# A change to a kernel

A Trainium2 kernel in raw Bass. Each change is traced through the code before it is run; then its result is given, and at the end why.

## The inputs

From the reference program:

~~~python
kernel_name = 'mk_xattn_ffn_d4_seqx_r4_c5ddf2'
~~~

The reference program's inputs, by name, type and shape:

~~~text
x: float32 [8, 256, 256]
ctx_768: float32 [8, 256, 192]
L0_xattn_Wv: float32 [128, 256]
L0_xattn_bv: float32 [128]
L0_xattn_Wt: float32 [128, 192]
L0_xattn_bt: float32 [128]
L0_ffn_shared_up: float32 [2, 128, 256]
L0_ffn_shared_down: float32 [2, 256, 128]
L0_ffn_routed_up: float32 [16, 128, 256]
L0_ffn_routed_down: float32 [16, 256, 128]
L0_ffn_router_w: float32 [16, 256]
L1_xattn_Wq: float32 [256, 1024]
L1_xattn_Wk: float32 [192, 1024]
L1_xattn_Wv: float32 [192, 1024]
L1_xattn_Wo: float32 [1024, 256]
L1_xattn_bo: float32 [256]
L1_ffn_w_gate: float32 [1024, 256]
L1_ffn_w_up: float32 [1024, 256]
L1_ffn_w_down: float32 [256, 1024]
L2_xattn_Wq: float32 [256, 512]
L2_xattn_Wk: float32 [192, 512]
L2_xattn_Wv: float32 [192, 512]
L2_xattn_Wo: float32 [512, 256]
L2_xattn_bo: float32 [256]
L2_ffn_Wv: float32 [256, 256]
L2_ffn_bv: float32 [256]
L2_ffn_Wg: float32 [8, 256]
L2_ffn_bg: float32 [8]
L2_ffn_Wp: float32 [8, 8, 256]
L2_ffn_alpha: float32 []
L2_ffn_g_r: float32 [8]
L2_ffn_b_r: float32 [8]
L2_ffn_g_c: float32 [8]
L2_ffn_b_c: float32 [8]
L2_ffn_W1: float32 [8, 32, 256]
L2_ffn_b1: float32 [8, 32]
L2_ffn_W2: float32 [8, 256, 32]
L2_ffn_b2: float32 [8, 256]
L3_xattn_W_d2v: float32 [256, 192]
L3_xattn_b_d2v: float32 [256]
L3_xattn_W_img: float32 [256, 256]
L3_xattn_b_img: float32 [256]
L3_xattn_W_txt: float32 [256, 256]
L3_xattn_b_txt: float32 [256]
L3_xattn_W_att0: float32 [128, 256]
L3_xattn_b_att0: float32 [128]
L3_xattn_W_att1: float32 [128, 256]
L3_xattn_b_att1: float32 [128]
L3_xattn_W_f1: float32 [1024, 512]
L3_xattn_b_f1: float32 [1024]
L3_xattn_W_f2: float32 [256, 1024]
L3_xattn_b_f2: float32 [256]
L3_ffn_Wr: float32 [256, 8]
L3_ffn_br: float32 [8]
L3_ffn_W1: float32 [8, 256, 1024]
L3_ffn_b1: float32 [8, 1024]
L3_ffn_W2: float32 [8, 1024, 256]
L3_ffn_b2: float32 [8, 256]
~~~

## The kernel

This version passes the check below. Parts that the changes do not touch are left out, as marked.

~~~python
import concourse.bass as bass
from concourse import mybir
from concourse.alu_op_type import AluOpType as ALU
from contextlib import ExitStack
F32 = mybir.dt.float32
BF16 = mybir.dt.bfloat16
F32R = mybir.dt.float32r
I32 = mybir.dt.int32
ACT = mybir.ActivationFunctionType
AX = mybir.AxisListType.X
ds = bass.ds
P = 128
D = 256
KD = D // P
# ... lines 15 to 17 left out
NT = T // P
CH = 512
NC = T // CH
TPC = CH // P
# ... lines 22 to 32 left out
        self.sem, self.n, self.loop = sem, 0, None
# ... lines 34 to 44 left out
    def step(self, eng, ins):
        self.mark(ins)
        self.wait(eng)
# ... lines 48 to 53 left out
        outer, K.sem = K.sem, take
        emit(K)
        K.sem = outer
# ... lines 57 to 70 left out
    K.x_in = [K.sem(f"start_x{c}") for c in range(NC)]
# ... lines 72 to 74 left out
        def _(sp):
            for c in range(NC):
                sp.dma_start(K.X[:, c * TPC:(c + 1) * TPC, :], rows[:, c * TPC:(c + 1) * TPC, :]).then_inc(K.x_in[c], 16)
        @block.vector
        def _(dve):
            dve.memset(K.zero[:], 0.0)
            dve.memset(K.blank[:], 0.0).then_inc(blank0, 1)
            dve.wait_ge(blank0, 1)
            dve.memset(K.blank[:, D:D + 1].bitcast(I32), ABSENT)
        @block.gpsimd
        def _(pool):
            pool.memset(K.ident[:], 0.0).then_inc(id0, 1)
            pool.memset(K.ones[:], 1.0)
            pool.memset(K.round[:], ROUND)
            pool.wait_ge(id0, 1)
            pool.affine_select(out=K.ident[:], in_=K.ident[:], compare_op=ALU.not_equal, fill=1.0, base=0,
                               pattern=[[-1, P]], channel_multiplier=1).then_inc(id0, 1)
            pool.wait_ge(id0, 2)
            pool.tensor_copy(K.identb[:], K.ident[:])
# ... lines 94 to 97 left out
        def _(sp):
            sp.dma_start(K.a["out"].rearrange("b (h p) d -> p (b h) d", p=P), K.X[:]).then_inc(stored, 16)
            sp.wait_ge(stored, 16)
# ... lines 101 to 104 left out
        self.K = K
        small = ctx.enter_context(K.nc.sbuf_tensor(f"{name}_small", [P, 6, NT], F32))
        self.mean2, self.dif, self.var, self.std, self.rstd, self.nmr = (small[:, i, :] for i in range(6))
        self.counted, self.coef_ok, self.std_ok = (K.sem(f"{name}_{x}") for x in ("stats", "coef", "std"))
    def vector(self, dve, have_stats):
        K, o = self.K, self.K.dve_order
# ... lines 111 to 128 left out
    def factors(self, t):
        return self.rstd[:, ds(t, 1)], self.nmr[:, ds(t, 1)]
def layernorm(K, name, load=None, keep=None, have_stats=False, maxima=None, constants=None):
    nc, X, XT, bank = K.nc, K.X, K.XT, K.bank
# ... lines 133 to 135 left out
        norm = Normaliser(K, name, ctx)
        xn = ctx.enter_context(nc.sbuf_tensor(name + "_xn", [P, U, G, D], F32))
        xn_ready, t_done, t_read, kept = (K.sem(f"{name}_{x}") for x in ("xn", "tdone", "tread", "kept"))
# ... lines 139 to 145 left out
                def _(sp):
                    load(sp)
            if constants:
                @block.gpsimd
                def _(pool):
                    constants(pool)
            if keep is not None:
                @block.gpsimd
                def _(pool):
                    def body(g, u):
                        pool.wait_ge(xn_ready, G * (g + 1))
                        pool.tensor_copy(keep[:, ds(g * G, G), :], xn[:, u, :, :]).then_inc(kept, 1)
                    groups(pool, body)
# ... lines 159 to 195 left out
            def _(pe):
                def body(g, u):
                    pe.wait_ge(xn_ready, G * (g + 1))
                    pe.wait_ge(t_read, KD * g)
                    for k in range(KD):
                        for j in range(G):
                            last = pe.transpose(bank[u * KD + k][:, j * P:(j + 1) * P], xn[:, u, j, k * P:(k + 1) * P], K.ident[:])
                        last.then_inc(t_done, 1)
                groups(pe, body)
# ... lines 205 to 213 left out
        self.K, self.first, self.last, self.raw = K, first, last, raw
# ... lines 215 to 217 left out
        self.loaded = {i: K.sem(f"{name}_loaded{i}") for i in range(first, last)}
# ... lines 219 to 223 left out
        lo, hi = piece * self.PIECE, (piece + 1) * self.PIECE
# ... lines 225 to 229 left out
        return sum(len(self.parts(p)) for p in range(pieces))
# ... lines 231 to 245 left out
        lo, hi = self.span(i)
        act.activation(self.q[:, lo:hi], self.raw[:, lo:hi], ACT.Abs, accum_out=sums[:, i:i + 1]).then_inc(summed, 1)
    def low(self, pool, piece):
        for i, lo, hi in self.parts(piece):
# ... lines 250 to 252 left out
        for i, lo, hi in self.parts(piece):
# ... lines 254 to 260 left out
    def step(self, pool, n):
        piece = n // 3
        if n % 3 == 0:
            self.low(pool, piece)
        elif n % 3 == 1:
            self.compare_high(pool, piece)
        else:
            self.combine(pool, piece)
# ... lines 269 to 276 left out
    nc, a, X, XT, CT, bank, ternary = K.nc, K.a, K.X, K.XT, K.CT, K.bank, K.ternary
# ... lines 278 to 280 left out
        def sb(n, shape, dt=F32):
            return ctx.enter_context(nc.sbuf_tensor("l0x_" + n, shape, dt))
        wv, wt, bv, bt = sb("wv", [P, KD, HV]), sb("wt", [P, 2, HV]), sb("bv", [P, 1]), sb("bt", [P, 1])
        vT, tT, sq = sb("vT", [P, 2, CH]), sb("tT", [P, 2, CH]), sb("sq", [P, 2, 2, CH])
        norm, rn = sb("norm", [P, 2, 2 * TPC]), sb("rn", [P, 2, 2 * TPC])
# ... lines 286 to 288 left out
        loaded = K.sem("l0x_loaded")
        xn, small, share = sb("xn", [P, 2, TPC, D]), sb("small", [P, 6, NT]), sb("share", [P, NW])
        mean2, dif, var, std, rstd, nmr = (small[:, n, :] for n in range(6))
        HALF = NT // 2
        var_ok, std_ok, xn_ok, t_done, t_read, share_ok = (K.sem("l0x_" + n) for n in ("var", "std", "xn", "tdone", "tread", "share"))
# ... lines 294 to 297 left out
            def _(sp):
                load_rows(sp, wv, a["L0_xattn_WvT"], loaded)
                load_rows(sp, wt, a["L0_xattn_WtT"], loaded)
                sp.dma_start(bv[:], a["L0_xattn_bv"].rearrange("(p a) -> p a", a=1)).then_inc(loaded, 16)
                sp.dma_start(bt[:], a["L0_xattn_bt"].rearrange("(p a) -> p a", a=1)).then_inc(loaded, 16)
                load_rows(sp, CT, a["ctxT"], K.ctx_loaded)
                sp.dma_start(CT[HALF_C:P, 1, :], a["ctxT"][P:DC, :]).then_inc(K.ctx_loaded, 16)
                ternary.load(sp)
                back.load(sp)
            @block.gpsimd
            def _(pool):
                for i, (_, rows, cols) in enumerate(TERNARY):
                    last = pool.memset(share[:, i:i + 1], 1.0 / (rows * cols))
                last.then_inc(share_ok, 1)
# ... lines 312 to 442 left out
                def factors(h):
                    w = slice(h * HALF, (h + 1) * HALF)
                    dve.wait_ge(std_ok, h + 1)
                    o.step(dve, dve.reciprocal(rstd[:, w], std[:, w]))
                    o.step(dve, dve.scalar_tensor_tensor(nmr[:, w], mean2[:, w], -0.5, rstd[:, w], ALU.mult, ALU.mult))
                def normalise(c):
                    if c >= 2:
                        dve.wait_ge(t_done, KD * (c - 1))
                    for j in range(TPC):
                        t = c * TPC + j
                        dve.tensor_scalar(xn[:, c % 2, j, :], X[:, t, :], rstd[:, t:t + 1], nmr[:, t:t + 1], ALU.mult, ALU.add).then_inc(xn_ok, 1)
# ... lines 454 to 512 left out
    nc, a, X, XT, bank, ternary = K.nc, K.a, K.X, K.XT, K.bank, K.ternary
    NS, ER, TOP = 2, 16, 4
    E = NS + ER
# ... lines 516 to 519 left out
        def sb(n, shape, dt=F32):
            return ctx.enter_context(nc.sbuf_tensor("l0f_" + n, shape, dt))
        wr, gates = sb("wr", [P, KD, ER]), sb("gates", [P, NT, E])
        XH, XL = sb("xh", [P, KD, T], F32R), sb("xl", [P, KD, T], F32R)
        xn = sb("xn", [P, 2, TPC, D])
        lg, vals, top, rep = sb("lg", [P, NT, ER]), sb("vals", [P, NT, W]), sb("top", [P, NT, 8]), sb("rep", [P, NT, W])
        ex, mask, mx, sm = sb("ex", [P, NT, ER]), sb("mask", [P, NT, ER]), sb("mx", [P, NT, 1]), sb("sm", [P, NT, 1])
        wu, wd = [sb(f"wu{s}", [P, D]) for s in range(2)], [sb(f"wd{s}", [P, D]) for s in range(2)]
        wu_r = [[sb(f"wu{part}{s}", [P, D], F32R) for part in ("hi", "lo")] for s in range(2)]
        wd_r = [[sb(f"wd{part}{s}", [P, D], F32R) for part in ("hi", "lo")] for s in range(2)]
        h, h_hi, h_lo = sb("h", [P, 2, CH]), sb("hhi", [P, 2, CH], F32R), sb("hlo", [P, 2, CH], F32R)
        norm = Normaliser(K, "l0f_ln", ctx)
        back = TernaryWeights(K, ctx, "l0f_back", FRONT_TERNARY, len(TERNARY), K.raw[:, 0:6144])
        xn_ok, t_done, t_read, x_hi, x_lo, logits, sh, xp, ones_ok, wr_in = (
            K.sem("l0f_" + n) for n in ("xn", "tdone", "tread", "xhi", "xlo", "logits", "shifted", "exp", "ones", "wrin"))
        up_done, gelu_done, hi_done, lo_done, y_done, added, w_hi, w_ok = (
            K.sem("l0f_" + n) for n in ("updone", "gelu", "hi", "lo", "ydone", "added", "whi", "wok"))
        loaded = [K.sem(f"l0f_loaded{s}") for s in range(2)]
# ... lines 538 to 688 left out
                def normalise(c):
                    if c >= 2:
                        dve.wait_ge(t_done, KD * (c - 1))
                    for j in range(TPC):
                        rstd, nmr = norm.factors(c * TPC + j)
                        dve.tensor_scalar(xn[:, c % 2, j, :], X[:, c * TPC + j, :], rstd, nmr, ALU.mult, ALU.add).then_inc(xn_ok, 1)
                def rest(n):
                    c = n % NC
                    dve.wait_ge(hi_done, n + 1)
                    if n >= 2:
                        dve.wait_ge(y_done, n - 1)
                    dve.tensor_tensor(h_lo[:, c % 2, :], h[:, c % 2, :], h_hi[:, c % 2, :].bitcast(F32), ALU.subtract).then_inc(lo_done, 1)
# ... lines 701 to 749 left out
def load_attention_weights(K, eng, name, free=None):
    long, H = ATTENTION[name]
    n = 0
    for i, (w, part) in enumerate(zip(attention_raw(K, H), ("Wq", "Wk", "Wv", "Wo"))):
# ... lines 754 to 761 left out
    K.raw_needed[name] = K.raw_count
# ... lines 763 to 765 left out
    LOADED = 16 * 5
    def __init__(self, K, ctx):
        def sb(n, shape, dt=F32):
            return ctx.enter_context(K.nc.sbuf_tensor("view_" + n, shape, dt))
        self.K = K
        self.x = K.raw[:, 4096:8192].rearrange("p (k t) -> p k t", k=KD)
        self.q, self.lift = sb("q", [P, KD, T], BF16), sb("lift", [P, 2, KD, CH])
        self.weights, self.bias = sb("w", [P, TERNARY_AT[8] - TERNARY_AT[3]], BF16), sb("bias", [P, 6])
        self.staged = [sb(f"staged{i}", [P, CH]) for i in range(2)]
        self.item, self.part, self.wide, self.s, self.inv = sb("item", [P, 3]), sb("part", [P, 2, 2 * NC]), sb("wide", [P, 3]), sb("s", [P, 3]), sb("inv", [P, 3])
        self.row, self.top, self.scale = sb("row", [1, 3, P]), sb("top", [1, 3]), sb("scale", [P, 4])
        self.loaded, self.item_ok, self.top_ok, self.s_ok, self.inv_ok, self.scale_ok, self.lifted, self.quantised, self.part_ok = (
            K.sem("view_" + n) for n in ("loaded", "item", "top", "s", "inv", "scale", "lifted", "quantised", "part"))
# ... lines 779 to 785 left out
        for n, lo, hi in (("d2v", 0, 2), ("img", 2, 4), ("att0", 4, 5), ("att1", 5, 6)):
# ... lines 787 to 789 left out
        cols = TERNARY[i][2]
# ... lines 791 to 797 left out
        lo, hi, w = ((0, 1, 3), (1, 2, 4), (2, 4, 6))[g]
        dve.tensor_scalar(self.scale[:, lo:hi], self.K.wscale[:, w:w + hi - lo], self.s[:, one], None, ALU.mult).then_inc(self.scale_ok, 1)
def cross_attention(K, name, have_stats, ctx_max=None, following=None, vision=None):
    nc, a, X, CT, bank = K.nc, K.a, K.X, K.CT, K.bank
# ... lines 802 to 809 left out
    with ExitStack() as ctx:
        def sb(n, shape, dt=F32):
            return ctx.enter_context(nc.sbuf_tensor(f"{name}_{n}", shape, dt))
        wq, wk, wv, wo = ([sb(n + part, [P, kt, cols], F32R) for part in ("hi", "lo")]
                          for n, kt, cols in (("wq", KD, HD), ("wk", 2, HD), ("wv", 2, HD), ("wo", HP, D)))
        raw_q, raw_k, raw_v, raw_o = attention_raw(K, H)
        bo = sb("bo", [P, D])
        norm = Normaliser(K, name, ctx)
# ... lines 818 to 820 left out
        xn = [flat[:, 3072 + s * 512:3584 + s * 512].rearrange("p (t d) -> p t d", t=QT) for s in range(2)]
        xhi, xlo = ([sb(f"{n}{s}", [P, KD, S], F32R) for s in range(2)] for n in ("xhi", "xlo"))
# ... lines 823 to 828 left out
        w_hi, wqk_lo, wv_lo, wo_lo, w_zero, bo_ok, split_done = (
            K.sem(f"{name}_{x}") for x in ("whi", "wqklo", "wvlo", "wolo", "wzero", "bo", "split"))
        xn_ok, xlo_ok, c_hi, c_ok, unit_done, unit_read = (
            K.sem(f"{name}_{x}") for x in ("xn", "xlo", "chi", "c", "unitdone", "unitread"))
        s_done = [K.sem(f"{name}_sdone{i}") for i in range(2)]
        pv_done = [K.sem(f"{name}_pvdone{i}") for i in range(2)]
        max_done, exp_done, rs_ok, norm_ok, t_done, pt_ok = (
            K.sem(f"{name}_{x}") for x in ("maxdone", "expdone", "rs", "normed", "tdone", "pt"))
        o_hi, o_lo, y_done, x_bo, x_added = (K.sem(f"{name}_{x}") for x in ("ohi", "olo", "ydone", "xbo", "xadded"))
# ... lines 838 to 858 left out
        before = {}
# ... lines 860 to 865 left out
        with nc.Block() as block:
# ... lines 867 to 1006 left out
            def _(act):
# ... lines 1008 to 1012 left out
                def copy(u):
# ... lines 1014 to 1027 left out
                    elif kind == "w":
# ... lines 1029 to 1035 left out
                        elif g == 1:
                            for b in range(2):
                                last = act.activation(view.x[:, half, c * CH + b * S:c * CH + (b + 1) * S], place[u][:, b * S:(b + 1) * S], ACT.Identity,
                                                      bias=view.bias[:, 2 + half:3 + half], scale=view.scale[:, 1:2], accum_out=K.avg[:, half, 2 * c + b:2 * c + b + 1])
# ... lines 1040 to 1091 left out
            def _(dve):
# ... lines 1093 to 1095 left out
                def normalise(b):
                    if b >= 2:
                        dve.wait_ge(unit_done, number["x", b - 2] + 1)
                    for j in range(QT):
                        rstd, nmr = norm.factors(b * QT + j)
                        dve.tensor_scalar(xn[b % 2][:, j, :], X[:, b * QT + j, :], rstd, nmr, ALU.mult, ALU.add).then_inc(xn_ok, 1)
                def low_x(b):
                    dve.wait_ge(unit_read, number["x", b] + 1)
                    dve.tensor_tensor(xlo[b % 2][:], place["x", b][:].rearrange("p (a s) -> p a s", a=2), xhi[b % 2][:].bitcast(F32),
                                      ALU.subtract).then_inc(xlo_ok, 1)
# ... lines 1106 to 1196 left out
            def _(pool):
# ... lines 1198 to 1215 left out
                def bias(b):
# ... lines 1217 to 1260 left out
def l1_ffn(K):
    nc, a, X, bank = K.nc, K.a, K.X, K.bank
    N, G = 1024, TPC
    KN = N // P
    with ExitStack() as ctx:
        def sb(n, shape, dt=F32):
            return ctx.enter_context(nc.sbuf_tensor("l1f_" + n, shape, dt))
        q = sb("q", [P, TERNARY_AT[3]], BF16)
        qg, qu, qd = (q[:, TERNARY_AT[i]:TERNARY_AT[i + 1]].rearrange("p (k n) -> p k n", n=TERNARY[i][2]) for i in range(3))
        norm = Normaliser(K, "l1f_ln", ctx)
        xn, xq, XQ = sb("xn", [P, 2, G, D]), sb("xq", [P, 2, G, D]), sb("xq_t", [P, KD, T], BF16)
        inv, scl, sg, su = sb("inv", [P, NT]), sb("scl", [P, NT]), sb("sg", [P, NT]), sb("su", [P, NT])
        g, h, hq, hT = sb("g", [P, 2, N]), sb("h", [P, 2, N]), sb("hq", [P, 2, N]), sb("hT", [P, 2, KN, P], BF16)
        amax, hscl, down = sb("amax", [P, NT]), sb("hscl", [P, NT]), sb("down", [P, NT])
        minus = sb("minus", [P, 1])
        loaded, const, xn_ok, x_max, x_scl, xq_ok, x_turned, xT_ok, factors = (
            K.sem("l1f_" + n) for n in ("loaded", "const", "xn", "xmax", "xscl", "xq", "xturned", "xt", "factors"))
        gate_done, up_done, gate_ok, h_ok, hscl_ok, lifted, turned, hT_ok, y_done, added, down_ok = (
            K.sem("l1f_" + n) for n in ("gate", "up", "gateok", "hok", "hscl", "lifted", "turned", "htok", "ydone", "added", "down"))
        gb, ub, tb, yb, xb = bank[0:2], bank[2:4], bank[4:6], bank[6], bank[7]
        with nc.Block() as block:
            @block.sync
            def _(sp):
                sp.dma_start(q[:], K.qweights[:, 0:TERNARY_AT[3]]).then_inc(loaded, 16)
                sp.wait_ge(loaded, 16)
            @block.gpsimd
            def _(pool):
                def normalise(c):
                    if c >= 2:
                        pool.wait_ge(xq_ok, G * (c - 1))
                        pool.wait_ge(x_max, c - 1)
                    for j in range(G):
                        rstd, nmr = norm.factors(c * G + j)
                        pool.tensor_scalar(xn[:, c % 2, j, :], X[:, c * G + j, :], rstd, nmr, ALU.mult, ALU.add).then_inc(xn_ok, 1)
# ... lines 1295 to 1367 left out
            def _(act):
# ... lines 1369 to 1372 left out
                def silu(t, half):
# ... lines 1374 to 1378 left out
                def lift_hidden(t):
# ... lines 1380 to 1382 left out
                    act.activation(hq[:, t % 2, :], h[:, t % 2, :], ACT.Identity, bias=K.round[:], scale=hscl[:, t:t + 1]).then_inc(lifted, 1)
                def copy_turned(t):
                    if t >= 2:
                        act.wait_ge(y_done, t - 1)
                    for half in range(2):
                        act.wait_ge(turned, 2 * t + half + 1)
                        act.activation(hT[:, t % 2, half * TPC:(half + 1) * TPC, :].rearrange("p i n -> p (i n)"), tb[half][:],
                                       ACT.Identity, bias=minus[:]).then_inc(hT_ok, 1)
# ... lines 1391 to 1408 left out
            def _(dve):
                o = K.dve_order
                def row_scales(c):
                    w = slice(c * G, (c + 1) * G)
                    dve.wait_ge(xn_ok, G * (c + 1))
                    dve.tensor_reduce(inv[:, w], xn[:, c % 2, :, :], AX, ALU.max, apply_absolute_value=True).then_inc(x_max, 1)
# ... lines 1415 to 1417 left out
                    dve.tensor_scalar(sg[:, w], inv[:, w], K.wscale[:, 0:1], None, ALU.mult).then_inc(factors, 1)
                    dve.tensor_scalar(su[:, w], inv[:, w], K.wscale[:, 1:2], None, ALU.mult).then_inc(factors, 1)
                def hidden(t):
                    dve.wait_ge(up_done, t + 1)
                    dve.wait_ge(factors, 2 * (t // G + 1))
                    if t >= 2:
                        dve.wait_ge(lifted, t - 1)
                    for half in range(2):
                        w = slice(half * CH, (half + 1) * CH)
                        dve.wait_ge(gate_ok, 2 * t + half + 1)
                        dve.scalar_tensor_tensor(h[:, t % 2, w], ub[half][:], su[:, t:t + 1], g[:, t % 2, w], ALU.mult, ALU.mult).then_inc(h_ok, 1)
                    if t >= 2:
                        add_output(t - 2)
                    dve.wait_ge(h_ok, 2 * (t + 1))
# ... lines 1432 to 1436 left out
                def add_output(t):
                    dve.wait_ge(y_done, t + 1)
                    dve.wait_ge(down_ok, t + 1)
                    dve.scalar_tensor_tensor(X[:, t, :], yb[:, 0:D], down[:, t:t + 1], X[:, t, :], ALU.mult, ALU.add).then_inc(added, 1)
# ... lines 1441 to 1460 left out
def l2_ffn(K):
    nc, a, X, XT, bank = K.nc, K.a, K.X, K.XT, K.bank
    E, INNER, PROJ, TOP = 8, 32, 8, 2
    NH = E * INNER
    N1 = E + NH + E * PROJ
    W = E + 8 - TOP
    HALVES = 2
    TH, CPH = NT // HALVES, NC // HALVES
    with ExitStack() as ctx:
        def sb(n, shape, dt=F32):
# ... lines 1471 to 1489 stand in the diff
            def _(sp):
                n = load_rows(sp, wv, a["L2_ffn_WvT"], loaded) + load_rows(sp, w1, a["L2_ffn_W1cat"], loaded)
                n += load_rows(sp, w2, a["L2_ffn_W2cat"], loaded)
                small = [(bv[:], a["L2_ffn_bv"]), (b1[:, 0:E + NH], a["L2_ffn_b1cat"].partition_broadcast(P)), (b2[:], a["L2_ffn_b2"]),
                         (alpha[:], a["L2_ffn_alpha"].partition_broadcast(P)),
                         (gb[:].rearrange("p a b e -> p (a b e)"), a["L2_ffn_gb"].partition_broadcast(P))]
                for dst, src in small:
                    sp.dma_start(dst, src).then_inc(loaded, 16)
                assert n + 16 * len(small) == LOADED
# ... lines 1499 to 1534 stand in the diff
                        for j in range(TPC):
                            last = pe.transpose(bank[6 + k][:, j * P:(j + 1) * P], hid[:, c * TPC + j, k * P:(k + 1) * P], K.ident[:])
# ... lines 1537 to 1562 stand in the diff
                    if c + 1 < NC:
                        turn_hidden(c + 1)
                    outputs(c, 1)
# ... lines 1566 to 1578 stand in the diff
                def root_var(h):
                    act.wait_ge(var_ok, h + 1)
                    act.activation(var[:], var[:], ACT.Sqrt).then_inc(std_ok, 1)
                def exp_silu(h):
                    act.wait_ge(sh, h + 1)
                    act.activation(ex[:], ex[:], ACT.Exp).then_inc(xp, 1)
                    w = slice(h * TH, (h + 1) * TH)
                    act.activation(hid[:, w, :], r[:, w, E:E + NH], ACT.Silu).then_inc(silu, 1)
                def copy_turned(c):
# ... lines 1588 to 1596 stand in the diff
                act.wait_ge(loaded, LOADED)
                copy_v(0)
# ... lines 1599 to 1616 stand in the diff
                bc, b8 = [P, 2, TH, E], [P, 2 * TH, E]
                zf, zcf = z[:].rearrange("p a t e -> p (a t) e"), zc[:].rearrange("p a t e -> p (a t) e")
                def normalise(c):
                    if c >= 2:
                        dve.wait_ge(t_done, KD * (c - 1))
# ... lines 1622 to 1627 stand in the diff
                        dve.wait_ge(s_done, t + 1)
                        dve.tensor_tensor(r[:, t, :], bank[2 + t % 2][:, 0:N1], b1[:], ALU.add).then_inc(r_ok, 1)
                def choose(h):
                    w = slice(h * TH, (h + 1) * TH)
                    dve.wait_ge(r_ok, TH * (h + 1))
                    pv = r[:, w, E + NH:N1]
                    o.step(dve, dve.tensor_tensor(pv2[:], pv, pv, ALU.mult))
# ... lines 1635 to 1639 left out
                    o.step(dve, dve.tensor_tensor(zcf, zf, mean[:].unsqueeze(2).to_broadcast(b8), ALU.subtract))
# ... lines 1641 to 1645 left out
                    o.step(dve, dve.tensor_tensor(zcf, zcf, var[:].unsqueeze(2).to_broadcast(b8), ALU.mult))
                    o.step(dve, dve.tensor_tensor(zc[:], zc[:], gb[:, 0, :, :].unsqueeze(2).to_broadcast(bc), ALU.mult))
                    o.step(dve, dve.tensor_tensor(zc[:], zc[:], gb[:, 1, :, :].unsqueeze(2).to_broadcast(bc), ALU.add))
                    dve.wait_ge(sg, 1)
                    o.step(dve, dve.scalar_tensor_tensor(vals[:, :, 0:E], zc[:, 1, :, :], alpha[:], zc[:, 0, :, :], ALU.mult, ALU.add))
                    select_top(K, dve, o, vals, top, rep, mask[:], E, TOP)
                    dve.tensor_tensor(ex[:], vals[:, :, 0:E], top[:, :, 0:1].to_broadcast([P, TH, E]), ALU.subtract).then_inc(sh, 1)
                def weigh(h):
                    w = slice(h * TH, (h + 1) * TH)
                    dve.wait_ge(xp, h + 1)
# ... lines 1656 to 1665 stand in the diff
                        xt = X[:, c * TPC + j, :]
                        dve.tensor_tensor(xt, xt, bank[4 + j // 2][:, (j % 2) * D:(j % 2 + 1) * D], ALU.add).then_inc(added, 1)
                    for j in range(TPC):
                        dve.wait_ge(added, TPC * c + j + 1)
                        token_stats(K, dve, c * TPC + j)
                o.mark(dve.memset(vals[:, :, E:W], NEG))
                o.mark(dve.memset(b1[:, E + NH:N1], 0.0))
                norm.vector(dve, K.first < 5)
# ... lines 1674 to 1692 stand in the diff
    n_p = sum(len(parts) for parts, _ in items)
    work = [(x, q, i) for i, (parts, _) in enumerate(items) for x, q in parts]
    with ExitStack() as ctx:
        def sb(n, shape, dt=F32):
            return ctx.enter_context(nc.sbuf_tensor(f"{name}_{n}", shape, dt))
        part_max, item_max = sb("pmax", [P, n_p]) if maxima is None else maxima, sb("imax", [P, n_i])
        top, inv = sb("top", [n_i, 1]), sb("inv", [P, n_i]) if inverse is None else inverse
        maxed, turned, topped, spread, inv_ok, scaled = (K.sem(f"{name}_{x}") for x in ("maxed", "turned", "topped", "spread", "inv", "scaled"))
        with nc.Block() as block:
            @block.vector
            def _(dve):
                o = K.dve_order
                if maxima is None:
                    o.step(dve, dve.memset(part_max[:], 0.0))
                    n = 0
                    for parts, _ in items:
                        for x, q in parts:
# ... lines 1710 to 1713 left out
                for i, (parts, _) in enumerate(items):
# ... lines 1715 to 1734 left out
            def _(pe):
                pe.wait_ge(maxed, n_i)
                pe.transpose(K.bank[0][0:n_i, 0:P], item_max[:], K.ident[:]).then_inc(turned, 1)
                pe.wait_ge(topped, 1)
                pe.matmul(K.bank[1][:, 0:n_i], top[:].to_broadcast([n_i, P]), K.ident[0:n_i, 0:n_i], start=True, stop=True).then_inc(spread, 1)
            @block.scalar
            def _(act):
                act.wait_ge(inv_ok, n_i)
                for x, q, i in work[:-1]:
                    p = x.shape[0]
                    act.activation(x, x, ACT.Identity, bias=K.round[0:p, :], scale=inv[0:p, i:i + 1]).then_inc(scaled, 1)
def bit_linear(K, name, jobs, relu=False, maxima=None):
# ... lines 1747 to 1750 left out
    with ExitStack() as ctx:
        scale = ctx.enter_context(nc.sbuf_tensor(name + "_scale", [P, len(jobs)], F32))
        scale_ok, done, read = K.sem(name + "_scale"), K.sem(name + "_done"), K.sem(name + "_read")
        with nc.Block() as block:
# ... lines 1755 to 1777 left out
            def _(act):
                act.sem_inc(read, R)
                act.wait_ge(scale_ok, len(jobs))
                with act.Fori(0, NC) as c:
                    for u, (j, m) in enumerate(units):
                        out, bias = jobs[j][3], jobs[j][6]
                        act.wait_ge(done, c * len(units) + u + 1)
                        act.activation(out[:, m, ds(c * CH, CH)], K.bank[u % R][:], ACT.Relu if relu else ACT.Identity,
                                       bias=bias[:, m:m + 1], scale=scale[:, j:j + 1]).then_inc(read, 1)
def shared_key_attention(K, name, F, kv, area, avg, maxima):
    nc, bank = K.nc, K.bank
    QT, A = S // P, kv.shape[1]
    R, L = 4, 3
    N = A * B
    sc, tp, yb, kb_t = bank[0:3], bank[3:5], bank[5:7], bank[7]
    with ExitStack() as ctx:
        def sb(n, shape, dt=F32):
            return ctx.enter_context(nc.sbuf_tensor(f"{name}_{n}", shape, dt))
# ... lines 1796 to 1800 left out
        kb_ok, fs_ok, s_done, k_done, kt_ok, max_ok, exp_ok, rs_ok, pr_ok, t_done, pt_ok, y_done, added = (
            K.sem(f"{name}_{x}") for x in ("kb", "fs", "sdone", "kdone", "kt", "max", "exp", "rs", "pr", "tdone", "pt", "ydone", "added"))
        with nc.Block() as block:
            @block.gpsimd
            def _(pool):
                for n in range(N):
                    i, b = divmod(n, B)
                    if n >= 2:
                        pool.wait_ge(k_done, n - 1)
                    pool.tensor_copy(kb[:, n % 2, :], kv[:, i, b * S:(b + 1) * S]).then_inc(kb_ok, 1)
# ... lines 1811 to 1850 left out
            def _(act):
# ... lines 1852 to 1858 left out
                def normalise(n):
                    act.wait_ge(rs_ok, n + 1)
                    for q in range(QT):
                        last = act.activation(pr[:, n % R, q, :], pr[:, n % R, q, :], ACT.Identity, scale=rs[:, n % R, q:q + 1])
                    last.then_inc(pr_ok, 1)
# ... lines 1864 to 1876 left out
            def _(dve):
# ... lines 1878 to 1892 left out
                def factors(n):
                    dve.wait_ge(exp_ok, QT * (n + 1))
                    if n >= R:
                        dve.wait_ge(pr_ok, n - R + 1)
                    o.step(dve, dve.reciprocal(rs[:, n % R, :], sums[:, n % R, :]))
                    dve.tensor_scalar(rs[:, n % R, :], rs[:, n % R, :], 0.1, None, ALU.mult).then_inc(rs_ok, 1)
# ... lines 1899 to 1936 left out
    step = 15
    K.slots_blank_n = 16 * -(-tiles // step)
# ... lines 1939 to 1942 left out
def place_and_route(K, hid, qh, qf2, inv, scale2, bias2, colsum, rows, xT, wr, br, wu, const, out_tables):
    nc, a, X, bank = K.nc, K.a, K.X, K.bank
# ... lines 1945 to 1948 left out
    with ExitStack() as ctx:
        def sb(n, shape, dt=F32):
            return ctx.enter_context(nc.sbuf_tensor("l3t_" + n, shape, dt))
# ... lines 1952 to 1961 left out
        mean2, dif, var, std, rstd, nmr = (coef[:, i, :] for i in range(6))
        q_ok, y_done, x_ok, shift_ok, lifted = (K.sem("l3t_" + n) for n in ("q", "ydone", "x", "shift", "lifted"))
        var_ok, std_ok, coef_ok, xn_ok, t_done, xT_ok = (K.sem("l3t_" + n) for n in ("var", "std", "coef", "xn", "tdone", "xt"))
# ... lines 1965 to 1967 left out
        with nc.Block() as block:
# ... lines 1969 to 1984 left out
            def _(act):
# ... lines 1986 to 1994 left out
                def normalise(c):
                    act.wait_ge(coef_ok, c + 1)
                    for j in range(TPC):
                        t = c * TPC + j
                        act.activation(row[t][:, 0:D], X[:, t, :], ACT.Identity, bias=nmr[:, j:j + 1], scale=rstd[:, j:j + 1]).then_inc(xn_ok, 1)
# ... lines 2000 to 2066 left out
            def _(dve):
# ... lines 2068 to 2091 left out
                def factors(c):
                    dve.wait_ge(std_ok, c + 1)
                    o.step(dve, dve.reciprocal(rstd, std))
                    dve.scalar_tensor_tensor(nmr, mean2, -0.5, rstd, ALU.mult, ALU.mult).then_inc(coef_ok, 1)
# ... lines 2096 to 2165 left out
def routed_tiles(K, name, E, N, wu, wd, b1, b2_src, tile_expert, tile_row, weights, weights_n, chosen):
    nc, bank = K.nc, K.bank
    HT, U, V = N // P, 6, 3
# ... lines 2169 to 2171 left out
    def part(area, at, n, k):
# ... lines 2173 to 2175 left out
    b2, hT = part(1, 0, D, E), [part(1, E * D + u * N, P, HT) for u in range(2)]
    x_in = [K.sem(f"{name}_xin{u}") for u in range(U)]
    acc_in, y_out = ([K.sem(f"{name}_{n}{u}") for u in range(V)] for n in ("accin", "yout"))
    b2_in, x_turned, xT_ok, up_done, w_act, w_dve, hT_act, hT_dve, y_done, y_biased, y_ok, nmax_ok, exp_ok = (
# ... lines 2180 to 2183 left out
    with ExitStack() as ctx:
        def sb(n, shape):
            return ctx.enter_context(nc.sbuf_tensor(f"{name}_{n}", shape, F32))
        nmax, sums, gate, ex = sb("nmax", [P, V]), sb("sums", [P, V]), sb("gate", [P, V]), sb("ex", [P, V, E])
# ... lines 2188 to 2326 left out
def l3_both(K):
    nc, a, X, XT, CT, bank = K.nc, K.a, K.X, K.XT, K.CT, K.bank
    N = 1024
    KN = N // P
    E = EXPERTS3
    with ExitStack() as ctx:
        def sb(n, shape, dt=F32, c=ctx):
            return c.enter_context(nc.sbuf_tensor("l3x_" + n, shape, dt))
# ... lines 2335 to 2414 left out
            def _(act):
                act.wait_ge(scale_ok, 1)
                for u, (c, m) in enumerate(units):
                    act.wait_ge(done, u + 1)
                    act.activation(hid[:, c, m, :], bank[u % 4][:], ACT.Relu, bias=bias["f1"][:, m:m + 1], scale=scale[:]).then_inc(read, 1)
            @block.vector
            def _(dve):
                dve.tensor_tensor(scale[:], s[:, 4:5], wsc["f1"], ALU.mult).then_inc(scale_ok, 1)
                dve.wait_ge(summed, 1)
                dve.tensor_scalar(colsum[:], bank[7][:, 0:D], Q_LIFT, None, ALU.mult)
                for u, (c, m) in enumerate(units):
                    dve.wait_ge(read, u + 1)
                    dve.tensor_reduce(hid_max[:, u:u + 1], hid[:, c, m, :], AX, ALU.max, apply_absolute_value=True)
            @block.gpsimd
            def _(pool):
                for t in range(NT):
                    pool.tensor_copy(slot_row(K, t)[:, D:D + 1].bitcast(I32), token[:, t:t + 1])
# ... lines 2432 to 2434 left out
            def _(dve):
                K.dve_order.step(dve, dve.tensor_tensor(out_scale[:, 0:1], s[:, 5:6], wsc["f2"], ALU.mult))
                dve.tensor_scalar(out_scale[:, 1:2], out_scale[:, 0:1], -1.0, None, ALU.mult)
# ... lines 2438 to 2455 left out
        def sb(n, shape, dt=F32):
            return ctx.enter_context(nc.sbuf_tensor(n, shape, dt))
# ... lines 2458 to 2478 left out
                def _(sp):
                    sp.wait_ge(K.ctx_loaded, 48)
# ... lines 2481 to 2538 left out
~~~

## The check

Each version is built for the chip and then run in the instruction-level simulator with its race detector on. The run must end, and the outputs must be finite and agree with the reference within bounds. A version can fail by a data race, a semaphore race, a deadlock, NaN or inf, wrong values, a read of memory that it has not written, or a refusal by the build. The simulator fills memory that was never written with NaN and refuses most reads of bytes that still belong to an earlier tile. The race detector takes semaphore waits and drains, with what follows from them, as order. Queue order serves between TensorE's matmuls and transposes, except in the row-tile case below; on another engine it does not order a compute instruction's write after an earlier compute instruction's read, whatever the distance. It also counts as data races, when nothing orders them, two engines on one PSUM bank and 32-partition quadrant, reads included; two matmuls from different row tiles of one tiling mode into one bank and quadrant; and two Pool instructions in which different Q7 cores both read or both write the same 16 partitions, the cores being counted from each operand's start partition. A wait on an engine's compute instruction covers its earlier compute instructions. Most reads of SBUF or PSUM bytes last written under another tensor's name are refused, padding included.

## Change 1, to the kernel above

~~~diff
--- before.py
+++ after.py
@@ -1471,19 +1471,27 @@
             return ctx.enter_context(nc.sbuf_tensor("l2f_" + n, shape, dt))
         wv, w1, w2 = sb("wv", [P, KD, D]), sb("w1", [P, KD, N1]), sb("w2", [P, KD, D])
         bv, b1, b2 = sb("bv", [P, KD]), sb("b1", [P, N1]), sb("b2", [E, D])
+        wv_r, w1_r, w2_r = ([sb(n + part, [P, KD, cols], F32R) for part in ("hi", "lo")] for n, cols in (("wv", D), ("w1", N1), ("w2", D)))
+        b2_r, ident_r = [sb("b2" + part, [E, D], F32R) for part in ("hi", "lo")], sb("ident_r", [P, P], F32R)
+        xh, xl = (sb(n, [P, 2, KD, CH], F32R) for n in ("xh", "xl"))
         gb, alpha = sb("gb", [P, 2, 2, E]), sb("alpha", [P, 1])
-        xn, vT, r = sb("xn", [P, 2, TPC, D]), sb("vT", [P, NC, KD, CH]), sb("r", [P, NT, N1])
+        xn, r = sb("xn", [P, 2, TPC, D]), sb("r", [P, NT, N1])
+        vT = [sb("vT" + part, [P, NC, KD, CH], F32R) for part in ("hi", "lo")]
         pv2, css = sb("pv2", [P, TH, E * PROJ]), sb("css", [P, TH * E])
         z, zc, mean, var = sb("z", [P, 2, TH, E]), sb("zc", [P, 2, TH, E]), sb("mean", [P, 2 * TH]), sb("var", [P, 2 * TH])
         vals, top, rep = sb("vals", [P, TH, W]), sb("top", [P, TH, 8]), sb("rep", [P, TH, W])
         mask, ex, sm, we = sb("mask", [P, TH, E]), sb("ex", [P, TH, E]), sb("sm", [P, TH, 1]), sb("we", [P, NT, E])
-        hid, hT, weT = sb("hid", [P, NT, NH]), sb("hT", [P, 2, 2, CH]), sb("weT", [E, 2, CH])
+        hid = sb("hid", [P, NT, NH])
+        hT = [sb("hT" + part, [P, 2, 2, CH], F32R) for part in ("hi", "lo")]
+        weT = [sb("weT" + part, [E, 2, CH], F32R) for part in ("hi", "lo")]
         norm = Normaliser(K, "l2f_ln", ctx)
         loaded = K.sem("l2f_loaded")
         xn_ready, t_done, t_read = (K.sem("l2f_" + n) for n in ("xn", "tdone", "tread"))
         names = ("vdone", "vok", "sdone", "rok", "css", "cok", "var", "std", "sh", "xp", "silu", "hok", "turned", "tok", "ydone", "added", "sig")
         v_done, v_ok, s_done, r_ok, css_ok, c_ok, var_ok, std_ok, sh, xp, silu, h_ok, turned, t_ok, y_done, added, sg = (
             K.sem("l2f_" + n) for n in names)
+        we_ok, xn_late = K.sem("l2f_weok"), K.sem("l2f_xnlate")
+        w_hi, w_ok, x_lo, v_lo, t_lo = (K.sem("l2f_" + n) for n in ("whi", "wok", "xlo", "vlo", "tlo"))
         LOADED = 16 * 8
         with nc.Block() as block:
             @block.sync
@@ -1499,36 +1507,49 @@
                 sp.wait_ge(loaded, LOADED)
             @block.tensor
             def _(pe):
+                def thirds(w, hi, lo):
+                    return [(w[part], x, k) for part, x in ((0, hi), (1, hi), (0, lo)) for k in range(KD)]
                 def turn_rows(c):
-                    pe.wait_ge(xn_ready, TPC * (c + 1))
+                    if c < 2:
+                        pe.wait_ge(xn_ready, TPC * (c + 1))
+                    else:
+                        pe.wait_ge(xn_late, TPC * (c - 1))
                     if c >= 2:
                         pe.wait_ge(t_read, KD * (c - 1))
+                        pe.wait_ge(x_lo, KD * (c - 1))
                     for k in range(KD):
                         for j in range(TPC):
                             last = pe.transpose(bank[4 + c % 2 * KD + k][:, j * P:(j + 1) * P], xn[:, c % 2, j, k * P:(k + 1) * P], K.ident[:])
                         last.then_inc(t_done, 1)
                 def first_products(c):
                     pe.wait_ge(t_read, KD * (c + 1))
+                    pe.wait_ge(x_lo, KD * (c + 1))
                     if c:
                         pe.wait_ge(v_ok, KD * c)
+                        pe.wait_ge(v_lo, KD * c)
                     for m in range(KD):
-                        for k in range(KD):
-                            last = pe.matmul(bank[m][:], wv[:, k, m * P:(m + 1) * P], XT[:, k, c * CH:(c + 1) * CH], start=k == 0, stop=k == KD - 1)
+                        for i, (w, x, k) in enumerate(thirds(wv_r, xh, xl)):
+                            last = pe.matmul(bank[m][:], w[:, k, m * P:(m + 1) * P], x[:, c % 2, k, :], start=i == 0, stop=i == 3 * KD - 1)
                         last.then_inc(v_done, 1)
+                def second_products(c):
                     pe.wait_ge(v_ok, KD * (c + 1))
+                    pe.wait_ge(v_lo, KD * (c + 1))
                     for j in range(TPC):
                         t = c * TPC + j
                         if t >= 2:
                             pe.wait_ge(r_ok, t - 1)
-                        for k in range(KD):
-                            last = pe.matmul(bank[2 + t % 2][:, 0:N1], vT[:, c, k, j * P:(j + 1) * P], w1[:, k, :], start=k == 0, stop=k == KD - 1)
+                        for i, (w, x, k) in enumerate(thirds(w1_r, *vT)):
+                            last = pe.matmul(bank[2 + t % 2][:, 0:N1], x[:, c, k, j * P:(j + 1) * P], w[:, k, :], start=i == 0, stop=i == 3 * KD - 1)
                         last.then_inc(s_done, 1)
                 def turn_hidden(c):
                     pe.wait_ge(h_ok, c // CPH + 1)
                     pe.wait_ge(v_ok, KD * NC)
+                    pe.wait_ge(v_lo, KD * NC)
                     pe.wait_ge(t_read, KD * NC)
+                    pe.wait_ge(x_lo, KD * NC)
                     if c:
                         pe.wait_ge(t_ok, 3 * c)
+                        pe.wait_ge(t_lo, 3 * c)
                     for j in range(TPC):
                         pe.transpose(bank[0][0:E, j * P:(j + 1) * P], we[:, c * TPC + j, :], K.ident[:])
                     for k in range(2):
@@ -1537,26 +1558,35 @@
                     last.then_inc(turned, 1)
                 def outputs(c, half):
                     pe.wait_ge(t_ok, 3 * (c + 1))
+                    pe.wait_ge(t_lo, 3 * (c + 1))
                     if c:
                         pe.wait_ge(added, TPC * (c - 1) + 2 * half + 2)
                     for j in (2 * half, 2 * half + 1):
                         w = slice(j * P, (j + 1) * P)
                         y = bank[4 + half][:, (j % 2) * D:(j % 2 + 1) * D]
-                        pe.matmul(y, weT[:, c % 2, w], b2[:], start=True, stop=False)
-                        for k in range(2):
-                            pe.matmul(y, hT[:, c % 2, k, w], w2[:, k, :], start=False, stop=False)
+                        for i, (part, x) in enumerate(((0, weT[0]), (1, weT[0]), (0, weT[1]))):
+                            pe.matmul(y, x[:, c % 2, w], b2_r[part][:], start=i == 0, stop=False)
+                        for part, x, k in thirds(w2_r, *hT):
+                            pe.matmul(y, x[:, c % 2, k, w], part[:, k, :], start=False, stop=False)
                         for k in range(KD):
-                            last = pe.matmul(y[:, k * P:(k + 1) * P], vT[:, c, k, w], K.ident[:], start=False, stop=k == KD - 1)
+                            for x in vT:
+                                last = pe.matmul(y[:, k * P:(k + 1) * P], x[:, c, k, w], ident_r[:], start=False, stop=k == KD - 1 and x is vT[1])
                     last.then_inc(y_done, 1)
                 turn_rows(0)
                 turn_rows(1)
-                pe.wait_ge(loaded, LOADED)
+                pe.wait_ge(w_ok, 1)
                 first_products(0)
                 turn_rows(2)
                 first_products(1)
+                pe.wait_ge(w_ok, 2)
+                second_products(0)
                 turn_rows(3)
                 first_products(2)
+                second_products(1)
                 first_products(3)
+                second_products(2)
+                second_products(3)
+                pe.wait_ge(w_ok, 5)
                 turn_hidden(0)
                 for c in range(NC):
                     outputs(c, 0)
@@ -1566,13 +1596,15 @@
             @block.scalar
             def _(act):
                 def copy_x(c):
+                    if c >= 2:
+                        act.wait_ge(v_done, KD * (c - 1))
                     for k in range(KD):
                         act.wait_ge(t_done, KD * c + k + 1)
-                        act.activation(XT[:, k, c * CH:(c + 1) * CH], bank[4 + c % 2 * KD + k][:], ACT.Copy).then_inc(t_read, 1)
+                        act.activation(xh[:, c % 2, k, :], bank[4 + c % 2 * KD + k][:], ACT.Copy).then_inc(t_read, 1)
                 def copy_v(c):
                     for m in range(KD):
                         act.wait_ge(v_done, KD * c + m + 1)
-                        act.activation(vT[:, c, m, :], bank[m][:], ACT.Identity, bias=bv[:, m:m + 1]).then_inc(v_ok, 1)
+                        act.activation(vT[0][:, c, m, :], bank[m][:], ACT.Identity, bias=bv[:, m:m + 1]).then_inc(v_ok, 1)
                 def root_css(h):
                     act.wait_ge(css_ok, h + 1)
                     act.activation(z[:, 1, :, :].rearrange("p t e -> p (t e)"), css[:], ACT.Sqrt, scale=1.0 / PROJ).then_inc(c_ok, 1)
@@ -1588,9 +1620,9 @@
                     act.wait_ge(turned, c + 1)
                     if c >= 2:
                         act.wait_ge(y_done, 2 * (c - 1))
-                    act.activation(weT[:, c % 2, :], bank[0][0:E, :], ACT.Copy).then_inc(t_ok, 1)
+                    act.activation(weT[0][:, c % 2, :], bank[0][0:E, :], ACT.Copy).then_inc(t_ok, 1)
                     for k in range(2):
-                        act.activation(hT[:, c % 2, k, :], bank[6 + k][:], ACT.Copy).then_inc(t_ok, 1)
+                        act.activation(hT[0][:, c % 2, k, :], bank[6 + k][:], ACT.Copy).then_inc(t_ok, 1)
                 norm.scalar(act)
                 copy_x(0)
                 copy_x(1)
@@ -1599,18 +1631,55 @@
                 copy_x(2)
                 copy_v(1)
                 copy_x(3)
+                copy_v(2)
+                copy_v(3)
                 act.activation(alpha[:], alpha[:], ACT.Sigmoid).then_inc(sg, 1)
                 root_css(0)
                 root_var(0)
-                copy_v(2)
                 exp_silu(0)
-                copy_v(3)
                 root_css(1)
                 copy_turned(0)
                 root_var(1)
                 exp_silu(1)
                 for c in range(1, NC):
                     copy_turned(c)
+            @block.gpsimd
+            def _(pool):
+                def split(w, parts):
+                    for k in range(KD):
+                        pool.tensor_scalar(parts[0][:, k, :], w[:, k, :], 1.0, None, ALU.mult).then_inc(w_hi, 1)
+                def rest(w, parts, n):
+                    pool.wait_ge(w_hi, n)
+                    for k in range(KD):
+                        last = pool.tensor_tensor(parts[1][:, k, :], w[:, k, :], parts[0][:, k, :].bitcast(F32), ALU.subtract)
+                    last.then_inc(w_ok, 1)
+                def normalise(c):
+                    pool.wait_ge(t_done, KD * (c - 1))
+                    for j in range(TPC):
+                        rstd, nmr = norm.factors(c * TPC + j)
+                        pool.tensor_scalar(xn[:, c % 2, j, :], X[:, c * TPC + j, :], rstd, nmr, ALU.mult, ALU.add).then_inc(xn_late, 1)
+                def weigh(h):
+                    pool.wait_ge(silu, h + 1)
+                    pool.wait_ge(we_ok, h + 1)
+                    w = slice(h * TH, (h + 1) * TH)
+                    hv = hid[:, w, :].rearrange("p t (e i) -> p (t e) i", i=INNER)
+                    pool.tensor_tensor(hv, hv, we[:, w, :].rearrange("p t e -> p (t e)").unsqueeze(2).to_broadcast([P, TH * E, INNER]), ALU.mult).then_inc(h_ok, 1)
+                pool.wait_ge(norm.coef_ok, 2)
+                pool.wait_ge(loaded, LOADED)
+                split(wv, wv_r)
+                split(w1, w1_r)
+                rest(wv, wv_r, 2)
+                rest(w1, w1_r, 4)
+                normalise(2)
+                normalise(3)
+                split(w2, w2_r)
+                pool.tensor_scalar(b2_r[0][:], b2[:], 1.0, None, ALU.mult).then_inc(w_hi, 1)
+                pool.tensor_scalar(ident_r[:], K.ident[:], 1.0, None, ALU.mult).then_inc(w_ok, 1)
+                rest(w2, w2_r, 6)
+                pool.wait_ge(w_hi, 7)
+                pool.tensor_tensor(b2_r[1][:], b2[:], b2_r[0][:].bitcast(F32), ALU.subtract).then_inc(w_ok, 1)
+                weigh(0)
+                weigh(1)
             @block.vector
             def _(dve):
                 o = K.dve_order
@@ -1622,6 +1691,25 @@
                     for j in range(TPC):
                         rstd, nmr = norm.factors(c * TPC + j)
                         dve.tensor_scalar(xn[:, c % 2, j, :], X[:, c * TPC + j, :], rstd, nmr, ALU.mult, ALU.add).then_inc(xn_ready, 1)
+                def low_x(c):
+                    if c >= 2:
+                        dve.wait_ge(v_done, KD * (c - 1))
+                    for k in range(KD):
+                        dve.wait_ge(t_read, KD * c + k + 1)
+                        dve.tensor_tensor(xl[:, c % 2, k, :], bank[4 + c % 2 * KD + k][:], xh[:, c % 2, k, :].bitcast(F32), ALU.subtract).then_inc(x_lo, 1)
+                def low_v(c):
+                    for m in range(KD):
+                        dve.wait_ge(v_ok, KD * c + m + 1)
+                        dve.scalar_tensor_tensor(vT[1][:, c, m, :], bank[m][:], bv[:, m:m + 1], vT[0][:, c, m, :].bitcast(F32),
+                                                 ALU.add, ALU.subtract).then_inc(v_lo, 1)
+                def low_turned(c):
+                    if c >= 2:
+                        dve.wait_ge(y_done, 2 * (c - 1))
+                    dve.wait_ge(t_ok, 3 * c + 1)
+                    dve.tensor_tensor(weT[1][:, c % 2, :], bank[0][0:E, :], weT[0][:, c % 2, :].bitcast(F32), ALU.subtract).then_inc(t_lo, 1)
+                    for k in range(2):
+                        dve.wait_ge(t_ok, 3 * c + k + 2)
+                        dve.tensor_tensor(hT[1][:, c % 2, k, :], bank[6 + k][:], hT[0][:, c % 2, k, :].bitcast(F32), ALU.subtract).then_inc(t_lo, 1)
                 def add_bias(c):
                     for j in range(TPC):
                         t = c * TPC + j
@@ -1656,10 +1744,7 @@
                     o.step(dve, dve.tensor_tensor(ex[:], ex[:], mask[:], ALU.mult))
                     o.step(dve, dve.tensor_reduce(sm[:], ex[:], AX, ALU.add))
                     o.step(dve, dve.reciprocal(sm[:], sm[:]))
-                    o.step(dve, dve.tensor_tensor(we[:, w, :], ex[:], sm[:].to_broadcast([P, TH, E]), ALU.mult))
-                    dve.wait_ge(silu, h + 1)
-                    hv = hid[:, w, :].rearrange("p t (e i) -> p (t e) i", i=INNER)
-                    dve.tensor_tensor(hv, hv, we[:, w, :].rearrange("p t e -> p (t e)").unsqueeze(2).to_broadcast([P, TH * E, INNER]), ALU.mult).then_inc(h_ok, 1)
+                    dve.tensor_tensor(we[:, w, :], ex[:], sm[:].to_broadcast([P, TH, E]), ALU.mult).then_inc(we_ok, 1)
                 def add_outputs(c):
                     for j in range(TPC):
                         dve.wait_ge(y_done, 2 * c + j // 2 + 1)
@@ -1674,19 +1759,29 @@
                 dve.wait_ge(norm.coef_ok, 2)
                 normalise(0)
                 normalise(1)
-                normalise(2)
+                low_x(0)
+                low_x(1)
                 dve.wait_ge(loaded, LOADED)
+                low_v(0)
+                low_x(2)
+                low_v(1)
                 add_bias(0)
-                normalise(3)
+                low_x(3)
+                low_v(2)
                 add_bias(1)
+                low_v(3)
                 choose(0)
                 add_bias(2)
                 weigh(0)
                 add_bias(3)
                 choose(1)
+                low_turned(0)
                 weigh(1)
+                low_turned(1)
                 for c in range(NC):
                     add_outputs(c)
+                    if c + 2 < NC:
+                        low_turned(c + 2)
 def global_quant(K, name, items, maxima=None, inverse=None):
     nc = K.nc
     n_i = len(items)
~~~

### Trace

1. The diff, hunk by hunk.
   - Allocation: adds `wv_r`, `w1_r`, `w2_r`, `b2_r`, `ident_r`, `xh`, `xl`; doubles `vT`, `hT`, `weT` into F32R hi/lo pairs; adds seven semaphores.
   - TensorE: three-term products, `second_products` split out, waits on `x_lo`, `v_lo`, `t_lo`, `w_ok`, `xn_late`; banks 0-7 as before.
   - ScalarE: copies write the hi parts; `copy_v(2)` and `copy_v(3)` move earlier.
   - Pool: new block with weight splits, `normalise(2)`, `normalise(3)` and the `hid` multiply.
   - VectorE: `low_x`, `low_v`, `low_turned`; `weigh` ends at `we_ok`; new order.

2. Sizes. `copy_x(0)` to `copy_x(3)` and the wait `v_ok, KD * NC` give NC=4, so T=2048, NT=16, TPC=4, KD=2, TH=8. E=8, NH=256, N1=8+256+64=328, W=14.

3. Does TensorE deadlock in the first half? `turn_rows(2)` needs `xn_late` 4, `t_read` 2, `x_lo` 2. Pool's `normalise(2)` needs only `t_done` 2, after `w_ok` 2, and neither depends on chunk 2. `first_products(1)` needs `x_lo` 4 and `v_lo` 2. VectorE runs `low_x(0)`, `low_x(1)`, `low_v(0)` before anything that needs chunk 2. `low_x(2)` needs `t_read` 6, from `turn_rows(2)`. `second_products(0)` at t=2 needs `r_ok` 1, and `add_bias(0)` follows `low_v(1)`, whose producer `first_products(1)` is earlier on TensorE. `second_products(1)` at t=6 needs `r_ok` 5, from `add_bias(1)`, after `low_v(2)`, which needs `first_products(2)`, earlier. `first_products(3)` needs `v_lo` 6, from that same `low_v(2)`. No cycle.

4. And the second half? `turn_hidden(0)` needs `h_ok` 1, from Pool `weigh(0)` (`silu` 1, `we_ok` 1). `copy_turned(0)` sits between `root_css(1)` and `root_var(1)`, so `choose(1)` waits on it; but `turn_hidden(0)` needs only `add_bias(3)`, which precedes `choose(1)`. `outputs(1, 0)` needs `t_lo` 6 and `added` 2: `low_turned(1)` and `add_outputs(0)` supply them. `low_turned(3)` needs `turned` 4, after `outputs(2, 0)`, which needs `t_lo` 9 and `added` 6, both earlier on VectorE. It closes.

5. Bank conflicts. ScalarE and VectorE now both read banks 4-7, 0-1, and 0/6/7. `low_x` waits `t_read, KD * c + k + 1`, `low_v` waits `v_ok`, `low_turned` waits `t_ok`, so each VectorE read follows the ScalarE read of its bank. TensorE rewrites wait for both counts: `turn_rows(2)` for `x_lo` 2, `first_products(1)` for `v_lo` 2, `turn_hidden(1)` for `t_lo` 3.

6. Reuse of SBUF. `copy_x(2)` rewrites slot 0 of `xh` after `v_done` 2; `first_products(0)` had itself waited for `x_lo` 2, so VectorE's read of `xh` is covered. `copy_turned(2)` waits `y_done` 2, after `outputs(0, 1)`, which waited `t_lo` 3. Pool's `normalise(2)` waits `t_done` 2 before rewriting `xn`. These close.

7. `weigh` lost an `o.step`: the `we` instruction reads `ex` and nothing waits directly. Does `choose(1)` overwrite `ex` too soon? It first steps on `pv2`, and that wait covers earlier VectorE instructions. It closes.

8. Semaphores and operands. `w_hi` goes 2, 4, 6, 7, and the waits 2, 4, 6, 7 match; `w_ok` goes 1 (wv), 2 (w1), 3 (ident), 4 (w2), 5 (b2). Each has one incrementing engine. Pool operands are all SBUF and start at partition 0, which meets the Trainium skill's PSUM page: GpSimd cannot touch PSUM. Each new VectorE instruction takes one tensor from PSUM, as that page allows. The `y` groups keep one `start=True` per 256-column half, and the first half is finished when the second starts.

9. Space per partition, in bytes, for l2f after the change. Does it fit?
   - wv 2048, w1 2624, w2 2048, bv 8, b1 1312, b2 1024, gb 128, alpha 4: 9196.
   - hi/lo weights 4096 + 5248 + 4096, b2 2048, ident_r 512: 16000.
   - xh and xl 16384; xn 8192; r 16·328·4 = 20992; vT pair 32768: 78336.
   - pv2 2048, css 256, z and zc 1024, mean and var 128, vals and rep 896, top 256, mask and ex 512, sm 32, we 512: 5664.
   - hid 16384, hT pair 16384, weT pair 8192 (partitions 0-7, but the bytes are reserved on all), norm 384: 41344.
   - Sum: 9196 + 16000 + 78336 + 5664 + 41344 = 150540. The growth is 61056.

10. What else is live? X `[P, NT, D]` is 16384, and XT, indexed `[:, k, c * CH...]`, is 16384; the change no longer writes XT, but it stays a shared buffer. `self.x = K.raw[:, 4096:8192]` puts K.raw at 8192 F32 columns or more, 32768 bytes. Is raw still held during `l2_ffn`? `view.x` is `[P, 2, T]` and is filled with `accum_out=K.avg`; `shared_key_attention(K, name, F, kv, area, avg, maxima)` reads `kv[:, i, b * S:(b + 1) * S]` together with `avg`. This suggests that raw carries the keys into layer 3, across `l2_ffn`. The allocation lines themselves are left out.

11. Sum with raw: 150540 + 16384 + 16384 + 32768 = 216076. The Trainium skill's SBUF page gives 224 KiB active and about 208 KiB usable after the descriptor scratch. The sum is about 3,200 over, before CT, ident, identb, ones, round, zero and blank. CT has two K-tiles and `l3_both` still takes it from K; if it has T columns it adds 16384, giving 232460, above even the full 229376. Without raw, X, XT and such a CT give 199692, which would fit; so the result turns on raw being held. Before the change the same set was about 171 KB and fitted.

12. Weighing. Waits, banks and slots all close, the riskiest being the `xh` rewrite, held by `v_done` behind `x_lo`. The remaining fault is space: 61056 more bytes beside X, XT, CT and a raw area that appears live. It would be met at the build, before anything runs. The forecast is a refusal for lack of SBUF, with doubt over the unseen lifetime of raw.

Verdict before the run: the build refuses it (chance of passing: 36 in 100).

### Result

The version passed the check. It also gave the right result on a Trainium2 chip.

## Why change 1 passed

A near version failed with a semaphore race:

~~~text
SemaphoreRace: Pool (I-14647) increments semaphore 130:l2f_xn from 8 to 9 and is not ordered after PE (I-14043)'s wait for it >= 8, which can be met by DVE (I-14692) (incremented it to 5), DVE (I-14693) (incremented it to 6), DVE (I-14694) (incremented it to 7), DVE (I-14695) (incremented it to 8) and also by DVE (I-14692) (incremented it to 5), DVE (I-14693) (incremented it to 6), DVE (I-14694) (incremented it to 7) and this update: on hardware the wait may pass after either.
~~~

From that version to this one:

~~~diff
--- before.py
+++ after.py
@@ -1491,5 +1491,5 @@
         v_done, v_ok, s_done, r_ok, css_ok, c_ok, var_ok, std_ok, sh, xp, silu, h_ok, turned, t_ok, y_done, added, sg = (
             K.sem("l2f_" + n) for n in names)
-        we_ok = K.sem("l2f_weok")
+        we_ok, xn_late = K.sem("l2f_weok"), K.sem("l2f_xnlate")
         w_hi, w_ok, x_lo, v_lo, t_lo = (K.sem("l2f_" + n) for n in ("whi", "wok", "xlo", "vlo", "tlo"))
         LOADED = 16 * 8
@@ -1511,5 +1511,8 @@
                     return [(w[part], x, k) for part, x in ((0, hi), (1, hi), (0, lo)) for k in range(KD)]
                 def turn_rows(c):
-                    pe.wait_ge(xn_ready, TPC * (c + 1))
+                    if c < 2:
+                        pe.wait_ge(xn_ready, TPC * (c + 1))
+                    else:
+                        pe.wait_ge(xn_late, TPC * (c - 1))
                     if c >= 2:
                         pe.wait_ge(t_read, KD * (c - 1))
@@ -1629,10 +1632,10 @@
                 copy_v(1)
                 copy_x(3)
+                copy_v(2)
+                copy_v(3)
                 act.activation(alpha[:], alpha[:], ACT.Sigmoid).then_inc(sg, 1)
                 root_css(0)
                 root_var(0)
-                copy_v(2)
                 exp_silu(0)
-                copy_v(3)
                 root_css(1)
                 copy_turned(0)
@@ -1655,5 +1658,5 @@
                     for j in range(TPC):
                         rstd, nmr = norm.factors(c * TPC + j)
-                        pool.tensor_scalar(xn[:, c % 2, j, :], X[:, c * TPC + j, :], rstd, nmr, ALU.mult, ALU.add).then_inc(xn_ready, 1)
+                        pool.tensor_scalar(xn[:, c % 2, j, :], X[:, c * TPC + j, :], rstd, nmr, ALU.mult, ALU.add).then_inc(xn_late, 1)
                 def weigh(h):
                     pool.wait_ge(silu, h + 1)
~~~

The fragile place is the handover of `xn` production from VectorE to Pool. Pool's `normalise(2)` waits only for `pool.wait_ge(t_done, KD * (c - 1))`, which is 2 and is reached by `turn_rows(0)`. At that point TensorE may still stand at `turn_rows(1)`'s wait for `xn_ready` 8.

In the near version Pool's `tensor_scalar` incremented `xn_ready` too. The message names this: Pool takes `l2f_xn` from 8 to 9 unordered after TensorE's wait for 8. That wait could be met by DVE's four increments, or by three of them plus Pool's, which would leave one VectorE tile of chunk 1 unproven.

This version gives Pool its own `xn_late`. `turn_rows` uses `xn_ready` 4 and 8 for chunks 0 and 1, and `xn_late` 4 and 8 from `TPC * (c - 1)` for chunks 2 and 3. Each count then has one incrementing engine, so no other engine's increment can stand in.

The repair also moves `copy_v(2)` and `copy_v(3)`, which the message does not concern. In the near version `copy_v(3)` came after `exp_silu(0)`, which waits for `sh` from `choose(0)`, while VectorE reaches `choose(0)` only after `low_v(3)`, which waits for that copy; the move removes this cycle.

The deciding rule comes from the message: an increment that a wait did not count, and that can stand in for one it counted, must be ordered after that wait or after the increments that the wait counted. The kernel before the change met it because VectorE alone ran all four `normalise` calls.

Space closes by result only: the build accepted the allocation, and the version also gave the right result on a chip.

The trace in hindsight. Steps 10 to 12 went wrong. The printed byte sum of step 9 recounts correctly to 150540, with a growth of 61056. Step 10 then assumed that `K.raw` stays allocated through `l2_ffn` as 32768 bytes separate from X and XT. The ground was only that `self.x = K.raw[:, 4096:8192]` and that a later function takes `kv` and `avg`. Neither line shows a lifetime or that `kv` is raw, and step 10 itself noted that the allocation is not printed. Step 11's 216076 therefore was no total. The accepted build shows that the assumed set is not what applied: with CT, which has T columns, it comes to 232460, above even the full 229376. Step 12 should have kept the verdict to the printed lines.

Step 8's "Each has one incrementing engine" is true, but it speaks of `w_hi` and `w_ok`. The trace never set Pool's `then_inc(xn_late, 1)` against VectorE's `then_inc(xn_ready, 1)`, nor asked how early `t_done` 2 lets Pool run. Step 12 then named the `xh` rewrite as riskiest instead.

To carry over. When part of a producer loop moves to another engine, check whether its increments share a semaphore with the old engine and are ordered neither after the consumer's earlier wait nor after the increments that this wait counts; a separate semaphore per engine closes it. A space sum that rests on a buffer whose lifetime is not printed should not decide a forecast.
